# A change to a kernel

A Trainium2 kernel in raw Bass. Each change is traced through the code before it is run; then its result is given, and at the end why.

## The inputs

From the reference program:

~~~python
kernel_name = 'mk_adaln_d1_jaxref_r8_c681f4'
~~~

The reference program's inputs, by name, type and shape:

~~~text
L0_attn_x: float32 [8, 512, 128]
L0_attn_w_qkv: float32 [384, 128]
L0_attn_w_out: float32 [128, 128]
L0_attn_b_out: float32 [128]
L0_ffn_k0: bool [256, 512]
L0_ffn_k1: bool [512, 512]
L0_ffn_k2: bool [512, 128]
L0_ffn_s0: float32 []
L0_ffn_s1: float32 []
L0_ffn_s2: float32 []
L0_c: float32 [8, 128]
L0_wmod: float32 [128, 768]
~~~

## The kernel

This version passes the check below. Parts that the changes do not touch are left out, as marked.

~~~python
from contextlib import ExitStack
import concourse.bass as bass
from concourse import mybir
F32 = mybir.dt.float32
BF16 = mybir.dt.bfloat16
U8 = mybir.dt.uint8
ALU = mybir.AluOpType
ACT = mybir.ActivationFunctionType
AX_X = mybir.AxisListType.X
P = 128
B = 8
S = 512
D = 128
H = 16
HD = D // H
QUAD = 4
NQ = H // QUAD
TB = S // P
HALF = 2 * S
F = 512
KC = F // P
PARTS = 3
# ... lines 23 to 29 stand in the diff
F_RING = 2
LAG = 2
def before(kinds, n, h):
    return sum(PATHS[m][k] in kinds for m in range(H) for k in range(2) if (m, k) <= (n, h))
N_D = before("D", H, 0)
N_A = before("A", H, 0)
N_V = before("V", H, 0)
# ... lines 37 to 52 stand in the diff
            return ctx.enter_context(nc.sbuf_tensor(name, shape, dt))
        def sem(name):
            return ctx.enter_context(nc.semaphore(name))
        Z = ctx.enter_context(nc.psum_tensor("Z", [P, 2, HALF], F32))
        SA = ctx.enter_context(nc.psum_tensor("SA", [P, 2, S], F32))
        OP = ctx.enter_context(nc.psum_tensor("OP", [P, S], F32))
        MB = ctx.enter_context(nc.psum_tensor("MB", [P, S], F32))
        MB4 = MB[:, :].rearrange("p (t d) -> p t d", t=TB)
        QH = sb("QH", [P, H, S], BF16)
        KH = sb("KH", [P, H, S], BF16)
        prob = sb("prob", [P, P_RING, TB * S])
# ... lines 64 to 68 left out
        SQ = sb("SQ", [P, PARTS, S], BF16)
        SK = sb("SK", [P, PARTS, S], BF16)
        rem = sb("rem", [P, 2, S])
        mx = sb("mx", [P, 2, QUAD * TB])
        ms = sb("ms", [QUAD * TB, P])
        mrem = sb("mrem", [QUAD * TB, P])
        mp = sb("mp", [QUAD * TB, PARTS, P], BF16)
        OT = sb("OT", [P, 2, S])
        num = sb("num", [P, S])
        den = sb("den", [P, S])
        xa = sb("xa", [P, TB, D])
# ... lines 80 to 86 stand in the diff
        h2T = sb("h2T", [P, S])
        hid = [sb("hid0", [P, KC, S]), sb("hid1", [P, KC, S])]
        y = sb("y", [P, TB, D])
        wq = sb("wq", [P, D])
        wk = sb("wk", [P, D])
        wv = sb("wv", [P, D])
        wo = sb("wo", [P, D])
        W0 = sb("W0", [P, F])
# ... lines 95 to 104 stand in the diff
        st2 = sb("st2", [P, TB, 6])
        mv2 = sb("mv2", [P, TB, 2])
        rs2 = sb("rs2", [P, TB])
        epst = sb("epst", [P, 1])
        stage = prob[:, 0, :]
        w_rows = stage[:, 0:4 * D].rearrange("p (k d) -> p k d", k=4)
        wm = stage[:, 512:512 + 6 * D]
        cT = stage[:, 1280:1280 + B]
        csil = stage[:, 1296:1296 + B]
        c_rows = stage[0:B, 1408:1408 + D]
# ... lines 115 to 131 stand in the diff
        s_zv = sem("s_zv")
        s_cv = sem("s_cv")
        s_q1 = sem("s_q1")
        s_cp = sem("s_cp")
        s_ln = sem("s_ln")
        s_p = sem("s_p")
# ... lines 138 to 143 stand in the diff
        s_qk = [sem(f"s_qk{g}") for g in range(NQ)]
        s_ot = sem("s_ot")
# ... lines 146 to 154 stand in the diff
        s_xa = sem("s_xa")
        s_xb = sem("s_xb")
        s_st1 = sem("s_st1")
        s_mv1 = sem("s_mv1")
        s_ln1 = sem("s_ln1")
        s_rs1 = sem("s_rs1")
        s_xn = sem("s_xn")
# ... lines 162 to 171 left out
        def need(eng, s, n):
            if not isinstance(n, int) or n > 0:
                eng.wait_ge(s, n)
# ... lines 175 to 177 left out
        def z_taken(eng, b, n, h):
            kind = PATHS[n][h]
            s, per = {"D": (s_cv, N_D), "A": (s_za, N_A), "V": (s_zv, N_V)}[kind]
            need(eng, s, b * per + before(kind, n, h))
        def cubic_ready(eng, b, n, h):
            if PATHS[n][h] == "D":
# ... lines 184 to 192 stand in the diff
                for b in range(B - 2, B + 2):
                    body(b)
            return run
        def col(i, b):
            return mod[:, i, bass.ds(b, 1)]
# ... lines 198 to 226 stand in the diff
            prev = misc_prev(b, i)
            if prev and not second:
                need(pe, s_taken[prev[0]], prev[1] + 1)
            if name == "hT":
# ... lines 231 to 276 stand in the diff
                if n == H:
                    b, n = b + 1, 0
                if not live(b):
# ... lines 280 to 286 left out
                for t in range(2):
                    k0_ = (2 * h + t) * P
                    mm = nc.tensor.matmul(Z[:, h, t * S:(t + 1) * S], KH[:, n, k0_:k0_ + P], QH[:, n, :],
                                          start=True, stop=True)
                mm.then_inc(s_z, 1)
            def logits(n, qts):
                beta, g = (b, n // QUAD + 2) if n < 8 else (b + 1, n // QUAD - 2)
                if not live(beta):
# ... lines 295 to 306 stand in the diff
                beta, g = (b, q) if q >= 0 else (b - 1, q + NQ)
                if not live(beta):
                    return
# ... lines 310 to 313 left out
                for j in range(QUAD):
                    hh = QUAD * g + j
                    mm = nc.tensor.matmul(OP[32 * j:32 * j + 2 * HD, :], Vq[:, tb, hh, :],
                                          prob[:, hh % P_RING, tb * S:(tb + 1) * S],
                                          start=(tb == 0), stop=(tb == TB - 1), skip_group_check=True)
                mm.then_inc(s_pv, 1)
            for n in range(H):
                logits(n, (0, 1))
# ... lines 322 to 335 stand in the diff
            pe_setup(pe)
# ... lines 337 to 348 stand in the diff
                    return
                need(act, s_z, 2 * H * b + 2 * n + h + 1)
                if PATHS[n][h] == "D":
                    i = before("D", n, h)
# ... lines 353 to 359 left out
            def log_of(n):
                beta, m = (b, n - 1) if n else (b - 1, H - 1)
                if live(beta):
                    cubic_ready(act, beta, m, 0)
                    cubic_ready(act, beta, m, 1)
                    nc.scalar.activation(cub[:, m % F_RING], cub[:, m % F_RING], ACT.Ln, scale=-1.0,
                                         bias=2.0).then_inc(s_ln, 1)
            def exp_of(n):
# ... lines 368 to 395 stand in the diff
                        act.wait_ge(s_gat[g], b * NQ * QUAD * 16)
                    nc.scalar.activation(den[:, :], den[:, :], ACT.Ln).then_inc(s_dln, 1)
                if at(8, 0, b - 1):
                    act.wait_ge(s_dln, b)
                    nc.scalar.activation(den[:, :], den[:, :], ACT.Exp, scale=-1.0).then_inc(s_dinv, 1)
                if at(9, 0, b + 2):
                    act.wait_ge(s_mv1, b + 3)
                    need(act, s_xn, b + 2)
                    nc.scalar.activation(rs1[:, :], mv1[:, :, 1], ACT.Ln, bias=epst[:, 0:1]).then_inc(s_ln1, 1)
                if at(9, 1, b + 2):
                    act.wait_ge(s_ln1, b + 3)
# ... lines 407 to 411 left out
                if at(14, 0, b - 1):
                    act.wait_ge(s_ln2, b)
                    nc.scalar.activation(rs2[:, :], rs2[:, :], ACT.Exp, scale=-0.5).then_inc(s_rs2, 1)
# ... lines 415 to 420 left out
                misc(n, 1)
        @block.scalar
        def _(act):
# ... lines 424 to 473 stand in the diff
                    return
                if PATHS[n][h] == "D":
                    i = before("D", n, h)
                    need(dve, s_sq, b * N_D + i)
                    need(dve, s_p, H * b + n + 1 - F_RING)
                    nc.vector.scalar_tensor_tensor(cub[:, n % F_RING, h, :], sq[:, (i - 1) % 2, :], 3.0, Z[:, h, :],
                                                   ALU.add, ALU.mult).then_inc(s_cv, 1)
# ... lines 481 to 485 left out
            def maxima(n, qts):
                beta, g = (b, n // QUAD + 2) if n < 8 else (b + 1, n // QUAD - 2)
                if not live(beta):
                    return
                j = n % QUAD
# ... lines 491 to 505 stand in the diff
                    .then_inc(s_taken[name], 1)
# ... lines 507 to 528 stand in the diff
                    beta, g = (b, q) if q >= 0 else (b - 1, q + NQ)
                    if live(beta):
                        i = NQ * beta + g
                        dve.wait_ge(s_pv, QUAD * (i + 1))
                        need(dve, s_gat[g % 2], (2 * beta + g // 2) * 2 * QUAD * 16)
                        nc.vector.tensor_copy(OT[:, g % 2, :], OP[:, :]).then_inc(s_ot, 1)
                if at(6, 0, b + 2):
                    dve.wait_ge(s_xa, 16 * (b + 3))
                    for t in range(TB):
                        bn = nc.vector.bn_stats(st1[:, t, :], xa[:, t, :])
                    bn.then_inc(s_st1, 1)
                if at(7, 1, b + 2):
                    dve.wait_ge(s_st1, b + 3)
                    need(dve, s_xn, b + 2)
                    apart(dve, b)
# ... lines 544 to 555 stand in the diff
                    need(dve, s_x1n, b - 1)
                    nc.vector.tensor_tensor(x1[:, :, :], MB4, xb[:, :, :], ALU.add).then_inc(s_taken["x1"], 1)
                if at(11, 0, b - 1):
                    dve.wait_ge(s_taken["x1"], b)
                    for t in range(TB):
                        bn = nc.vector.bn_stats(st2[:, t, :], x1[:, t, :])
                    bn.then_inc(s_st2, 1)
                if at(12, 0, b - 1):
                    dve.wait_ge(s_st2, b)
                    need(dve, s_x1n, b - 1)
                    apart(dve, b)
# ... lines 567 to 583 stand in the diff
                    nc.vector.tensor_tensor(y[:, :, :], MB4, x1k[:, :, :], ALU.add).then_inc(s_taken["y"], 1)
            for n in range(H):
                from_z(n, 0)
# ... lines 587 to 594 stand in the diff
            batches(lambda b: dve_batch(dve, b))(nc.vector)
        def pool_setup(pool):
            nc.gpsimd.memset(ident[:, :], 0.0).then_inc(s_id, 1)
            pool.wait_ge(s_id, 1)
            nc.gpsimd.affine_select(out=ident[:, :], in_=ident[:, :], compare_op=ALU.not_equal, fill=1.0, base=0,
# ... lines 600 to 606 stand in the diff
                    return
                i = before("AV", n, h)
                if PATHS[n][h] == "A":
# ... lines 610 to 614 left out
                nc.gpsimd.tensor_tensor(cc, zz, zz, ALU.mult).then_inc(s_q1, 1)
# ... lines 616 to 620 left out
            def normalise(beta, src, mv, rs, dst, s_rs, s_free, s_done, free):
# ... lines 622 to 624 left out
                for t in range(TB):
                    last = nc.gpsimd.tensor_scalar(dst[:, t, :], src[:, t, :], mv[:, t, 0:1], rs[:, t:t + 1],
                                                   ALU.subtract, ALU.mult)
                last.then_inc(s_done, 1)
            def v_in(beta, g):
                if live(beta):
                    i = NQ * beta + g
                    pool.wait_ge(s_taken["v"], beta + 1)
                    need(pool, s_pv, QUAD * (i + 1 - NQ))
                    apart(pool, beta)
                    hs = slice(QUAD * g, QUAD * (g + 1))
                    nc.gpsimd.tensor_copy(Vq[:, :, hs, 0:HD], Vn[:, :, hs, :]).then_inc(s_vq, 1)
# ... lines 637 to 644 stand in the diff
                        nc.gpsimd.tensor_scalar(dst[:, 1, :], rem[:, i, :], 1.0, 0.0, ALU.mult, ALU.add)\
                            .then_inc(s_part2, 1)
# ... lines 647 to 657 stand in the diff
                        pool.wait_ge(s_mp, k + 1)
                        nc.gpsimd.tensor_tensor(mrem[:, :], ms[:, :], mp[:, 0, :], ALU.subtract)\
                            .then_inc(s_mp, 1)
                        pool.wait_ge(s_mp, k + 2)
                        apart(pool, b)
                        nc.gpsimd.tensor_scalar(mp[:, 1, :], mrem[:, :], 1.0, 0.0, ALU.mult, ALU.add).then_inc(s_mp, 1)
                        pool.wait_ge(s_mp, k + 3)
                        nc.gpsimd.tensor_tensor(mp[:, 2, :], mrem[:, :], mp[:, 1, :], ALU.subtract)\
                            .then_inc(s_mp, 1)
                if at(8, 1, b - 1):
# ... lines 668 to 673 stand in the diff
                    pool.wait_ge(s_taken["x1"], b - 1)
                    need(pool, s_taken["y"], b - 2)
                    apart(pool, b)
                    nc.gpsimd.tensor_scalar(x1k[:, :, :], x1[:, :, :], 1.0, 0.0, ALU.mult, ALU.add).then_inc(s_x1k, 1)
# ... lines 678 to 691 left out
        @block.gpsimd
        def _(pool):
# ... lines 694 to 727 stand in the diff
                beta, gg = (b, g + 1) if g < NQ - 1 else (b + 1, 0)
                if live(beta):
                    sp_need(sp, b, s_mp, 4 * (NQ * beta + gg + 1))
# ... lines 731 to 736 stand in the diff
                beta, gg = (b, g - 2) if g >= 2 else (b - 1, g + 2)
# ... lines 738 to 744 stand in the diff
                        sp.dma_start(den[r:r + HD, :], OT[32 * j + HD:32 * j + 2 * HD, gg % 2, :]).then_inc(s_gat[gg % 2], 16)
                if g == 3 and live(b - 2):
                    sp_need(sp, b, s_taken["y"], b - 1)
                    sp.dma_start(out_t[:, bass.ds((b - 2) * TB, TB), :], y[:, :, :]).then_inc(s_out, 16)
        @block.sync
        def _(sp):
            sp_setup(sp)
            batches(lambda b: sp_batch(sp, b))(nc.sync)
            sp.wait_ge(s_out, 16 * B)
# ... lines 754 to 766 left out
        args.append(nc.dram_tensor(name, a.shape, mybir.dt.from_np(a.dtype), kind="ExternalInput").ap())
# ... lines 768 to 771 left out
~~~

## The check

Each version is built for the chip and then run in the instruction-level simulator with its race detector on. The run must end, and the outputs must be finite and agree with the reference within bounds. A version can fail by a data race, a semaphore race, a deadlock, NaN or inf, wrong values, a read of memory that it has not written, or a refusal by the build. The simulator fills memory that was never written with NaN and refuses most reads of bytes that still belong to an earlier tile. The race detector takes semaphore waits and drains, with what follows from them, as order. Queue order serves between TensorE's matmuls and transposes, except in the row-tile case below; on another engine it does not order a compute instruction's write after an earlier compute instruction's read, whatever the distance. It also counts as data races, when nothing orders them, two engines on one PSUM bank and 32-partition quadrant, reads included; two matmuls from different row tiles of one tiling mode into one bank and quadrant; and two Pool instructions in which different Q7 cores both read or both write the same 16 partitions, the cores being counted from each operand's start partition. A wait on an engine's compute instruction covers its earlier compute instructions. Most reads of SBUF or PSUM bytes last written under another tensor's name are refused, padding included.

## Change 1, to the kernel above

~~~diff
--- before.py
+++ after.py
@@ -23,7 +23,7 @@
 NROW = PARTS * PARTS * HD
 MROW = 96
 EPS = 1e-5
-LOADS = 11
+E_DMAS = PARTS + 1
 SCALE = HD ** -0.5
 PATHS = [("D", "D") for n in range(H)]
 P_RING = 8
@@ -37,16 +37,19 @@
 N_P = N_A + N_V
 assert N_D % 2 == 0 and N_P % 2 == 0
 MISC = [
-    (0, 0, "hT", 1), (0, 1, "mT0", 0), (1, 0, "q", 1), (2, 0, "k", 1), (3, 0, "h2T", -2), (3, 1, "l0_0", -2),
-    (4, 0, "l0_1", -2), (4, 1, "mT1", 0), (5, 0, "l0_2", -2), (5, 1, "l0_3", -2), (6, 0, "l1_0", -2),
-    (7, 0, "l1_1", -2), (8, 1, "mT2", 0), (9, 0, "l1_2", -2), (10, 0, "proj", -1), (10, 1, "x1", -1),
-    (11, 0, "l1_3", -2), (12, 0, "v", 1), (12, 1, "mT3", 1), (13, 0, "l2", -2), (14, 0, "y", -2),
+    (0, "hT", 1), (1, "q", 1), (2, "k", 1), (3, "h2T", -2), (4, "l0_0", -2), (5, "l0_1", -2), (6, "l0_2", -2),
+    (7, "l0_3", -2), (8, "l1_0", -2), (9, "l1_1", -2), (10, "x1", -1), (11, "l1_2", -2), (12, "l1_3", -2),
+    (13, "v", 1), (14, "y", -2),
 ]
-LONG = ("l1_0", "l1_1", "l1_2", "l1_3", "l2")
+LONG = ("l1_0", "l1_1", "l1_2", "l1_3", "y")
+STEP = {name: step for step, name, _ in MISC}
 def live(beta):
     return not isinstance(beta, int) or 0 <= beta < B
 def adaln_block(nc, x, w_qkv, w_out, b_out, k0, k1, k2, s0, s1, s2, c, wmod, out):
     x_t = x.rearrange("b (t p) d -> p (b t) d", p=P)
+    parts_q = nc.dram_tensor("parts_q", (NQ, PARTS, QUAD * HD, S), BF16, kind="Internal").ap()
+    parts_k = nc.dram_tensor("parts_k", (NQ, PARTS, QUAD * HD, S), BF16, kind="Internal").ap()
+    gate_rows = nc.dram_tensor("gate_rows", (B, 3 * D), F32, kind="Internal").ap()
     out_t = out.rearrange("b (t p) d -> p (b t) d", p=P)
     with ExitStack() as ctx:
         def sb(name, shape, dt=F32):
@@ -80,7 +83,11 @@
         xn = sb("xn", [P, TB, D])
         hT = sb("hT", [P, S])
         xb = sb("xb", [P, TB, D])
-        z12 = sb("z12", [P, S])
+        woG = sb("woG", [P, D])
+        W2G = sb("W2G", [P, KC, D])
+        gA = sb("gA", [P, 2 * D])
+        gB = sb("gB", [P, D])
+        one = sb("one", [1, P])
         x1 = sb("x1", [P, TB, D])
         x1k = sb("x1k", [P, TB, D])
         x1n = sb("x1n", [P, TB, D])
@@ -95,10 +102,8 @@
         W1 = sb("W1", [P, KC, F])
         W2 = sb("W2", [P, KC, D])
         ident = sb("ident", [P, P])
-        mod = sb("mod", [P, 8, B])
-        gtmp = sb("gtmp", [P, 3, B])
+        mod = sb("mod", [P, 4, B])
         sv = sb("sv", [P, 3])
-        bo = sb("bo", [P, 1])
         st1 = sb("st1", [P, TB, 6])
         mv1 = sb("mv1", [P, TB, 2])
         rs1 = sb("rs1", [P, TB])
@@ -115,17 +120,41 @@
         c_exp = stage[0:B, 1536:1536 + D]
         c_inv = stage[0:B, 1664:1664 + D]
         c_sil = stage[0:B, 1792:1792 + D]
+        side = prob[0:B, 2, :]
+        g_in = side[:, 0:2 * D]
+        g_sign = side[:, 256:256 + 2 * D]
+        g_abs = side[:, 512:512 + 2 * D]
+        g_row = side[:, 768:768 + 3 * D]
+        bo8 = side[:, 1280:1280 + D]
         k_u8 = prob[:, 1, :].bitcast(U8)
         k0u = k_u8[:, 0:2 * F].rearrange("p (a n) -> p a n", a=2)
         k1u = k_u8[:, 1024:1024 + KC * F].rearrange("p (a n) -> p a n", a=KC)
         k2u = k_u8[:, 4096:4096 + KC * D].rearrange("p (a n) -> p a n", a=KC)
-        s_ld = sem("s_ld")
+        ld_c = sem("ld_c")
+        ld_w = sem("ld_w")
+        ld_s = sem("ld_s")
+        ld_k = sem("ld_k")
         s_id = sem("s_id")
         s_apart = sem("s_apart")
-        s_su_pe = sem("s_su_pe")
-        s_su_v = sem("s_su_v")
-        s_su_a = sem("s_su_a")
-        s_su_g = sem("s_su_g")
+        s_eps = sem("s_eps")
+        s_cexp = sem("s_cexp")
+        s_silu = sem("s_silu")
+        s_csT = sem("s_csT")
+        s_csil = sem("s_csil")
+        s_wT = sem("s_wT")
+        s_wcp = sem("s_wcp")
+        s_modp = sem("s_modp")
+        s_mod = sem("s_mod")
+        s_gate = sem("s_gate")
+        s_gw = sem("s_gw")
+        s_sv = sem("s_sv")
+        s_wts = sem("s_wts")
+        s_W0 = sem("s_W0")
+        s_gA = sem("s_gA")
+        s_gB = sem("s_gB")
+        s_wog = sem("s_wog")
+        s_w2g = sem("s_w2g")
+        s_parts = sem("s_parts")
         s_z = sem("s_z")
         s_sq = sem("s_sq")
         s_za = sem("s_za")
@@ -138,6 +167,7 @@
         s_pv = sem("s_pv")
         s_a = sem("s_a")
         s_mx = sem("s_mx")
+        s_mt = sem("s_mt")
         s_ms = sem("s_ms")
         s_mp = sem("s_mp")
         s_mrow = [sem(f"s_mrow{g}") for g in range(NQ)]
@@ -146,9 +176,8 @@
         s_gat = [sem(f"s_gat{g}") for g in range(2)]
         s_vq = sem("s_vq")
         s_one = sem("s_one")
-        s_ones_k = sem("s_ones_k")
-        s_made = {m[2]: sem("made_" + m[2]) for m in MISC}
-        s_taken = {m[2]: sem("taken_" + m[2]) for m in MISC}
+        s_made = {m[1]: sem("made_" + m[1]) for m in MISC}
+        s_taken = {m[1]: sem("taken_" + m[1]) for m in MISC}
         s_part1 = sem("s_part1")
         s_part2 = sem("s_part2")
         s_part3 = sem("s_part3")
@@ -184,9 +213,11 @@
                 need(eng, s_cv, b * N_D + before("D", n, h))
             else:
                 need(eng, s_cp, b * N_P + before("AV", n, h))
+        def quad_before(b, n):
+            return (b, n // QUAD + 1) if n // QUAD < NQ - 1 else (b + 1, 0)
         def batches(body):
             def run(eng):
-                for b in range(-2, 3):
+                for b in range(-1, 3):
                     body(b)
                 with eng.Fori(3, B - 2) as b:
                     body(b)
@@ -198,29 +229,32 @@
         block = ctx.enter_context(nc.Block())
         def pe_setup(pe):
             pe.wait_ge(s_id, 2)
-            pe.wait_ge(s_ld, LOADS * 16)
+            pe.wait_ge(s_silu, 3)
+            nc.tensor.transpose(MB[:, 0:B], c_sil, ident[0:B, 0:B]).then_inc(s_csT, 1)
+            pe.wait_ge(ld_w, 3 * 16)
             for i in range(4):
-                mm = nc.tensor.transpose(MB4[:, i, :], w_rows[:, i, :], ident[:, :])
-            mm.then_inc(s_su_pe, 1)
-            pe.wait_ge(s_su_v, 9)
-            nc.tensor.transpose(MB[:, 0:B], c_sil, ident[0:B, 0:B]).then_inc(s_su_pe, 1)
-            pe.wait_ge(s_su_v, 10)
-            for i in range(6):
-                mm = nc.tensor.matmul(MB[:, 64 + i * B:64 + (i + 1) * B], wm[:, i * D:(i + 1) * D], csil,
+                mm = nc.tensor.transpose(SA[:, 0, i * D:(i + 1) * D], w_rows[:, i, :], ident[:, :])
+            mm.then_inc(s_wT, 1)
+            pe.wait_ge(s_csil, 1)
+            for n, i in enumerate((0, 1, 3, 4)):
+                nc.tensor.matmul(MB[:, 64 + n * B:64 + (n + 1) * B], wm[:, i * D:(i + 1) * D], csil,
+                                 start=True, stop=True)
+            for n, i in enumerate((2, 5)):
+                mm = nc.tensor.matmul(SA[0:B, 1, n * D:(n + 1) * D], csil, wm[:, i * D:(i + 1) * D],
                                       start=True, stop=True)
-            mm.then_inc(s_su_pe, 1)
-            pe.wait_ge(s_su_v, 19)
-            pe.wait_ge(s_one, 3)
-            pe.wait_ge(s_ones_k, 1)
+            mm.then_inc(s_modp, 1)
+            pe.wait_ge(s_mod, 1)
+            pe.wait_ge(s_wcp, 1)
+            pe.wait_ge(s_gate, 1)
         def misc_prev(b, i):
             while True:
                 i, b = (i - 1, b) if i else (len(MISC) - 1, b - 1)
-                if live(b + MISC[i][3]):
-                    return MISC[i][2], b + MISC[i][3]
+                if live(b + MISC[i][2]):
+                    return MISC[i][1], b + MISC[i][2]
                 if isinstance(b, int) and b < -2:
                     return None
         def misc_product(pe, b, i, second=False):
-            _, _, name, off = MISC[i]
+            _, name, off = MISC[i]
             beta = b + off
             if not live(beta):
                 return
@@ -231,46 +265,50 @@
                 pe.wait_ge(s_xn, beta + 1)
                 for t in range(TB):
                     mm = nc.tensor.transpose(MB4[:, t, :], xn[:, t, :], ident[:, :])
-            elif name[:2] == "mT":
-                g = int(name[2])
-                need(pe, s_mx, 64 * beta + 16 * ((g + 1) % NQ if name != "mT3" else 0) + 16)
-                gg = (g + 1) % NQ
-                mm = nc.tensor.transpose(MB[0:QUAD * TB, 0:P], mx[:, gg % 2, :], ident[:, :])
             elif name in "qk":
                 pe.wait_ge(s_taken["hT"], beta + 1)
                 mm = nc.tensor.matmul(MB[:, :], (wq if name == "q" else wk)[:, :], hT[:, :], start=True, stop=True)
             elif name == "v":
                 for t in range(TB):
                     mm = nc.tensor.matmul(MB4[:, t, :], hT[:, t * P:(t + 1) * P], wv[:, :], start=True, stop=True)
-            elif name == "proj":
+            elif name == "x1":
                 pe.wait_ge(s_att, beta + 1)
-                mm = nc.tensor.matmul(MB[:, :], wo[:, :], num[:, :], start=True, stop=True)
-            elif name == "x1":
-                pe.wait_ge(s_taken["proj"], beta + 1)
+                pe.wait_ge(s_wog, beta + 1)
                 for t in range(TB):
-                    mm = nc.tensor.transpose(MB4[:, t, :], z12[:, t * P:(t + 1) * P], ident[:, :])
+                    nc.tensor.matmul(MB4[:, t, :], num[:, t * P:(t + 1) * P], woG[:, :], start=True, stop=False)
+                    mm = nc.tensor.matmul(MB4[:, t, :], one[:, :], gA[0:1, D:2 * D], start=False, stop=True)
             elif name == "h2T":
                 pe.wait_ge(s_x1n, beta + 1)
                 for t in range(TB):
                     mm = nc.tensor.transpose(MB4[:, t, :], x1n[:, t, :], ident[:, :])
             elif name[:2] == "l0":
                 pe.wait_ge(s_taken["h2T"], beta + 1)
+                if isinstance(beta, int) and beta == 0:
+                    pe.wait_ge(s_wts, 2)
+                    pe.wait_ge(s_W0, 2)
                 m = int(name[3])
                 mm = nc.tensor.matmul(MB[:, :], W0[:, m * P:(m + 1) * P], h2T[:, :], start=True, stop=True)
-            elif name in LONG:
-                layer = int(name[1])
+            elif name[:2] == "l1":
                 if not second:
                     for m in range(KC):
-                        pe.wait_ge(s_taken[f"l{layer - 1}_{m}"], beta + 1)
+                        pe.wait_ge(s_taken[f"l0_{m}"], beta + 1)
+                m = int(name[3])
                 for kc in range(KC // 2, KC) if second else range(KC // 2):
-                    w = W2[:, kc, :] if layer == 2 else W1[:, kc, int(name[3]) * P:(int(name[3]) + 1) * P]
-                    mm = nc.tensor.matmul(MB[:, :], w, hid[layer - 1][:, kc, :], start=(kc == 0), stop=(kc == KC - 1))
+                    mm = nc.tensor.matmul(MB[:, :], W1[:, kc, m * P:(m + 1) * P], hid[0][:, kc, :],
+                                          start=(kc == 0), stop=(kc == KC - 1))
                 if not second:
                     return
             elif name == "y":
-                pe.wait_ge(s_taken["l2"], beta + 1)
-                for t in range(TB):
-                    mm = nc.tensor.transpose(MB4[:, t, :], z12[:, t * P:(t + 1) * P], ident[:, :])
+                if not second:
+                    pe.wait_ge(s_w2g, beta + 1)
+                    for m in range(KC):
+                        pe.wait_ge(s_taken[f"l1_{m}"], beta + 1)
+                for t in range(TB // 2, TB) if second else range(TB // 2):
+                    for kc in range(KC):
+                        mm = nc.tensor.matmul(MB4[:, t, :], hid[1][:, kc, t * P:(t + 1) * P], W2G[:, kc, :],
+                                              start=(kc == 0), stop=(kc == KC - 1))
+                if not second:
+                    return
             mm.then_inc(s_made[name], 1)
         def pe_batch(pe, b):
             def scores(b, n, h):
@@ -295,12 +333,21 @@
                     return
                 hh = QUAD * g + n % QUAD
                 if n % QUAD == 0 and qts[0] == 0:
-                    need(pe, s_qk[g], (beta + 1) * 2 * PARTS * PARTS * 16)
+                    need(pe, s_qk[g], (beta + 1) * E_DMAS * 16)
                 for qt in qts:
                     i = 64 * beta + TB * hh + qt
                     need(pe, s_mx, i - 1)
+                    if n % QUAD == 0 and qt == TB - 1:
+                        need(pe, s_ms, NQ * beta + g)
                     nc.tensor.matmul(SA[:, qt % 2, :], QH[0:MROW, hh, qt * P:(qt + 1) * P], KH[0:MROW, hh, :],
                                      start=True, stop=True).then_inc(s_a, 1)
+            def maxima_across(n):
+                beta, g = quad_before(b, n)
+                if n % QUAD or not live(beta):
+                    return
+                follows = n != 8 or live(b + 1)
+                pe.wait_ge(s_mx, TB * H * beta + TB * QUAD * (g + 1) + (2 if follows else 0))
+                nc.tensor.transpose(SA[0:QUAD * TB, 1, 0:P], mx[:, g % 2, :], ident[:, :]).then_inc(s_mt, 1)
             def with_v(n):
                 q = (n - LAG) // QUAD - 1
                 tb = (n - LAG) % QUAD
@@ -322,14 +369,16 @@
                 with_v(n)
                 misc_at(pe, b, n, 0)
                 scores(b, n + 1, 0)
-                logits(n, (2, 3))
+                logits(n, (2,))
+                maxima_across(n)
+                logits(n, (3,))
                 misc_at(pe, b, n, 1)
                 scores(b, n + 1, 1)
         def misc_at(pe, b, n, place):
             for i, m in enumerate(MISC):
-                if m[:2] == (n, place):
+                if m[0] == n and not place:
                     misc_product(pe, b, i)
-                elif place and m[0] == n and m[2] in LONG:
+                elif m[0] == n and m[1] in LONG:
                     misc_product(pe, b, i, second=True)
         @block.tensor
         def _(pe):
@@ -337,12 +386,14 @@
             batches(lambda b: pe_batch(pe, b))(nc.tensor)
         def act_setup(act):
             nc.scalar.preload_act_table_set("natural_log_exp_and_others")
-            act.wait_ge(s_ld, LOADS * 16)
-            nc.scalar.activation(c_exp, c_rows, ACT.Exp, scale=-1.0).then_inc(s_su_a, 1)
-            act.wait_ge(s_su_v, 1)
-            act.wait_ge(s_one, 2)
-            ones = KH[MROW:MROW + PARTS, :, :]
-            nc.scalar.activation(ones, ones, ACT.Identity, bias=1.0).then_inc(s_ones_k, 1)
+            act.wait_ge(ld_c, 16)
+            nc.scalar.activation(c_exp, c_rows, ACT.Exp, scale=-1.0).then_inc(s_cexp, 1)
+            act.wait_ge(s_eps, 1)
+            act.wait_ge(s_mv1, 1)
+            nc.scalar.activation(rs1[:, :], mv1[:, :, 1], ACT.Ln, bias=epst[:, 0:1]).then_inc(s_ln1, 1)
+            act.wait_ge(s_ln1, 1)
+            nc.scalar.activation(rs1[:, :], rs1[:, :], ACT.Exp, scale=-0.5).then_inc(s_rs1, 1)
+            act.wait_ge(s_mod, 3)
         def act_batch(act, b):
             def from_z(n, h):
                 if not live(b) or PATHS[n][h] == "V":
@@ -368,28 +419,31 @@
                 beta, m = (b, n - 1) if n else (b - 1, H - 1)
                 if live(beta):
                     need(act, s_ln, H * beta + m + 1)
+                    if isinstance(beta, int) and beta == 0 and m == 0:
+                        act.wait_ge(s_wts, 2)
+                        act.wait_ge(s_W0, 2)
+                        act.wait_ge(s_gw, 16)
                     need(act, s_pv, QUAD * (NQ * beta + m // QUAD - 1))
                     nc.scalar.activation(prob[:, m % P_RING, :], cub[:, m % F_RING].rearrange("p a n -> p (a n)"),
                                          ACT.Exp, scale=-1.0).then_inc(s_p, 1)
             def misc(n, place):
                 def at(step, where, beta):
                     return (n, place) == (step, where) and live(beta)
-                if at(0, 0, b + 1):
+                if at(STEP["hT"], 1, b + 1):
                     act.wait_ge(s_made["hT"], b + 2)
                     need(act, s_made["v"], b + 1)
                     nc.scalar.activation(hT[:, :], MB[:, :], ACT.Identity, scale=col(1, b + 1), bias=col(0, b + 1))\
                         .then_inc(s_taken["hT"], 1)
-                for i, (step, name, dst) in enumerate(((1, "q", SQ), (2, "k", SK))):
-                    if at(step, 0, b + 1):
+                for name, dst in (("q", SQ), ("k", SK)):
+                    if at(STEP[name], 1, b + 1):
                         act.wait_ge(s_made[name], b + 2)
-                        for g in range(NQ):
-                            need(act, s_qk[g], (b + 1) * 2 * PARTS * PARTS * 16)
+                        need(act, s_parts, (b + 1) * 2 * PARTS * 16)
                         nc.scalar.activation(dst[:, 0, :], MB[:, :], ACT.Copy, scale=SCALE if name == "q" else 1.0)\
                             .then_inc(s_part1, 1)
-                if at(3, 0, b - 2):
+                if at(STEP["h2T"], 1, b - 2):
                     act.wait_ge(s_made["h2T"], b - 1)
                     need(act, s_made["l0_3"], b - 2)
-                    nc.scalar.activation(h2T[:, :], MB[:, :], ACT.Identity, scale=col(4, b - 2), bias=col(3, b - 2))\
+                    nc.scalar.activation(h2T[:, :], MB[:, :], ACT.Identity, scale=col(3, b - 2), bias=col(2, b - 2))\
                         .then_inc(s_taken["h2T"], 1)
                 if at(7, 1, b - 1):
                     for g in range(2):
@@ -424,50 +478,65 @@
             act_setup(act)
             batches(lambda b: act_batch(act, b))(nc.scalar)
         def dve_setup(dve):
-            nc.vector.memset(epst[:, :], EPS).then_inc(s_su_v, 1)
-            nc.vector.memset(OP[:, :], 0.0)
-            dve.wait_ge(s_ld, LOADS * 16)
-            nc.vector.tensor_tensor(W0[:, :], k0u[:, 0, :], k0u[:, 1, :], ALU.subtract).then_inc(s_su_v, 1)
-            nc.vector.tensor_scalar(W1[:, :, :], k1u, 2.0, -1.0, ALU.mult, ALU.add)
-            nc.vector.tensor_scalar(W2[:, :, :], k2u, 2.0, -1.0, ALU.mult, ALU.add)
-            dve.wait_ge(s_su_v, 2)
-            nc.vector.tensor_scalar(W0[:, :], W0[:, :], 2.0, None, ALU.mult).then_inc(s_su_v, 1)
-            dve.wait_ge(s_su_a, 1)
-            nc.vector.tensor_scalar(c_exp, c_exp, 1.0, None, ALU.add).then_inc(s_su_v, 1)
-            dve.wait_ge(s_su_v, 4)
-            nc.vector.reciprocal(c_inv, c_exp).then_inc(s_su_v, 1)
-            dve.wait_ge(s_su_v, 5)
-            nc.vector.tensor_tensor(c_sil, c_rows, c_inv, ALU.mult).then_inc(s_su_v, 1)
-            dve.wait_ge(s_su_pe, 1)
+            nc.vector.memset(epst[:, :], EPS).then_inc(s_eps, 1)
+            dve.wait_ge(s_xa, 16)
+            for t in range(TB):
+                bn = nc.vector.bn_stats(st1[:, t, :], xa[:, t, :])
+            bn.then_inc(s_st1, 1)
+            dve.wait_ge(s_st1, 1)
+            for t in range(TB):
+                bn = nc.vector.bn_aggr(mv1[:, t, :], st1[:, t, :])
+            bn.then_inc(s_mv1, 1)
+            dve.wait_ge(s_cexp, 1)
+            nc.vector.tensor_scalar(c_exp, c_exp, 1.0, None, ALU.add).then_inc(s_silu, 1)
+            dve.wait_ge(s_silu, 1)
+            nc.vector.reciprocal(c_inv, c_exp).then_inc(s_silu, 1)
+            dve.wait_ge(s_silu, 2)
+            nc.vector.tensor_tensor(c_sil, c_rows, c_inv, ALU.mult).then_inc(s_silu, 1)
+            dve.wait_ge(s_rs1, 1)
+            for t in range(TB):
+                last = nc.vector.tensor_scalar(xn[:, t, :], xa[:, t, :], mv1[:, t, 0:1], rs1[:, t:t + 1],
+                                               ALU.subtract, ALU.mult)
+            last.then_inc(s_xn, 1)
+            dve.wait_ge(s_csT, 1)
+            nc.vector.tensor_copy(csil, MB[:, 0:B]).then_inc(s_csil, 1)
+            dve.wait_ge(s_wT, 1)
             for i, w in enumerate((wq, wk)):
                 nc.vector.tensor_copy(w[:, :].rearrange("p (g d j) -> p g d j", g=NQ, d=HD),
-                                      MB4[:, i, :].rearrange("p (g j d) -> p g d j", g=NQ, d=HD))\
-                    .then_inc(s_su_v, 1)
-            nc.vector.tensor_copy(wv[:, :], MB4[:, 2, :])
-            nc.vector.tensor_copy(wo[:, :], MB4[:, 3, :]).then_inc(s_su_v, 1)
-            dve.wait_ge(s_su_pe, 2)
-            nc.vector.tensor_copy(csil, MB[:, 0:B]).then_inc(s_su_v, 1)
-            dve.wait_ge(s_su_pe, 3)
-            M6 = MB[:, 64:64 + 6 * B].rearrange("p (i b) -> p i b", i=6)
-            nc.vector.tensor_copy(mod[:, 0:6, :], M6).then_inc(s_su_v, 1)
-            dve.wait_ge(s_su_v, 11)
-            for i in (1, 4):
-                nc.vector.tensor_scalar(mod[:, i, :], mod[:, i, :], 1.0, None, ALU.add)
-            for n, i in enumerate((2, 5)):
-                nc.vector.tensor_scalar(gtmp[:, 0, :], mod[:, i, :], 0.0, 2.0, ALU.is_ge, ALU.mult)
-                nc.vector.tensor_scalar(gtmp[:, 1, :], mod[:, i, :], -1.0, None, ALU.mult).then_inc(s_su_v, 1)
-                dve.wait_ge(s_su_v, 12 + 3 * n)
-                nc.vector.tensor_tensor(gtmp[:, 2, :], gtmp[:, 1, :], mod[:, i, :], ALU.max).then_inc(s_su_v, 1)
-                dve.wait_ge(s_su_v, 13 + 3 * n)
-                nc.vector.tensor_scalar(gtmp[:, 2, :], gtmp[:, 2, :], 0.25, None, ALU.max)
-                nc.vector.tensor_scalar(gtmp[:, 0, :], gtmp[:, 0, :], -1.0, None, ALU.add).then_inc(s_su_v, 1)
-                dve.wait_ge(s_su_v, 14 + 3 * n)
-                nc.vector.tensor_tensor(mod[:, i, :], gtmp[:, 0, :], gtmp[:, 2, :], ALU.mult).then_inc(s_su_g, 1)
-                dve.wait_ge(s_su_g, n + 1)
-            nc.vector.tensor_scalar(mod[:, 5, :], mod[:, 5, :], sv[:, 2:3], None, ALU.mult)
-            nc.vector.tensor_scalar(mod[:, 6, :], mod[:, 2, :], bo[:, 0:1], None, ALU.mult).then_inc(s_su_v, 1)
-            nc.vector.tensor_scalar(sv[:, 0:2], sv[:, 0:2], 2.0, None, ALU.mult).then_inc(s_su_v, 1)
-            dve.wait_ge(s_su_v, 19)
+                                      SA[:, 0, i * D:(i + 1) * D].rearrange("p (g j d) -> p g d j", g=NQ, d=HD))
+            nc.vector.tensor_copy(wv[:, :], SA[:, 0, 2 * D:3 * D])
+            nc.vector.tensor_copy(wo[:, :], SA[:, 0, 3 * D:4 * D]).then_inc(s_wcp, 1)
+            dve.wait_ge(s_modp, 1)
+            M4 = MB[:, 64:64 + 4 * B].rearrange("p (i b) -> p i b", i=4)
+            nc.vector.tensor_copy(mod[:, :, :], M4).then_inc(s_mod, 1)
+            dve.wait_ge(s_mod, 1)
+            for i in (1, 3):
+                nc.vector.tensor_scalar(mod[:, i, :], mod[:, i, :], 1.0, None, ALU.add).then_inc(s_mod, 1)
+            nc.vector.tensor_copy(g_in, SA[0:B, 1, 0:2 * D]).then_inc(s_gate, 1)
+        def dve_gates(dve):
+            dve.wait_ge(s_gate, 1)
+            nc.vector.tensor_scalar(g_sign, g_in, 0.0, 2.0, ALU.is_ge, ALU.mult)
+            nc.vector.tensor_scalar(g_abs, g_in, -1.0, None, ALU.mult).then_inc(s_gate, 1)
+            dve.wait_ge(s_gate, 2)
+            nc.vector.tensor_tensor(g_abs, g_abs, g_in, ALU.max).then_inc(s_gate, 1)
+            dve.wait_ge(s_gate, 3)
+            nc.vector.tensor_scalar(g_abs, g_abs, 0.25, None, ALU.max)
+            nc.vector.tensor_scalar(g_sign, g_sign, -1.0, None, ALU.add).then_inc(s_gate, 1)
+            dve.wait_ge(s_gate, 4)
+            nc.vector.tensor_tensor(g_sign, g_sign, g_abs, ALU.mult).then_inc(s_gate, 1)
+            dve.wait_ge(s_gate, 5)
+            dve.wait_ge(ld_s, 4 * 16)
+            nc.vector.tensor_scalar(g_row[:, 0:D], g_sign[:, 0:D], 1.0, None, ALU.mult)
+            nc.vector.tensor_tensor(g_row[:, D:2 * D], g_sign[:, 0:D], bo8, ALU.mult)
+            nc.vector.tensor_scalar(g_row[:, 2 * D:3 * D], g_sign[:, D:2 * D], sv[0:B, 2:3], None, ALU.mult)\
+                .then_inc(s_gate, 1)
+            nc.vector.tensor_scalar(sv[:, 0:2], sv[:, 0:2], 2.0, None, ALU.mult).then_inc(s_sv, 1)
+            nc.vector.memset(OP[:, :], 0.0)
+            dve.wait_ge(s_sv, 1)
+            dve.wait_ge(ld_k, 3 * 16)
+            nc.vector.tensor_tensor(W0[:, :], k0u[:, 0, :], k0u[:, 1, :], ALU.subtract).then_inc(s_W0, 1)
+            dve.wait_ge(s_W0, 1)
+            nc.vector.tensor_scalar(W0[:, :], W0[:, :], 2.0, None, ALU.mult).then_inc(s_W0, 1)
         def dve_batch(dve, b):
             def from_z(n, h):
                 if not live(b) or PATHS[n][h] == "A":
@@ -491,15 +560,22 @@
                 for qt in qts:
                     need(dve, s_a, 64 * beta + TB * (QUAD * g + j) + qt + 1)
                     if j == 0 and qt == 0:
-                        gg = (g + 2) % NQ
-                        name = f"mT{(gg - 1) % NQ}"
-                        need(dve, s_made[name], beta if g < 2 else beta + 1)
+                        need(dve, s_mt, NQ * beta + g - 1)
                     nc.vector.tensor_reduce(mx[:, g % 2, j * TB + qt:j * TB + qt + 1], SA[:, qt % 2, :], AX_X, ALU.max)\
                         .then_inc(s_mx, 1)
+            def take_maxima(n):
+                beta, g = quad_before(b, n)
+                if n % QUAD or not live(beta):
+                    return
+                i = NQ * beta + g
+                dve.wait_ge(s_mt, i + 1)
+                need(dve, s_mp, 4 * i)
+                nc.vector.tensor_scalar(ms[:, :], SA[0:QUAD * TB, 1, 0:P], -1.0, -1.0, ALU.mult, ALU.add)\
+                    .then_inc(s_ms, 1)
             def relu_of(name, beta):
                 layer, m = int(name[1]), int(name[3])
                 dve.wait_ge(s_made[name], beta + 1)
-                last = "l1_3" if layer == 0 else "l2"
+                last = "l1_3" if layer == 0 else "y"
                 if m == 0:
                     need(dve, s_made[last], beta)
                 nc.vector.tensor_scalar(hid[layer][:, m, :], MB[:, :], sv[:, layer:layer + 1], 0.0, ALU.mult, ALU.max)\
@@ -507,22 +583,14 @@
             def misc(n, place):
                 def at(step, where, beta):
                     return (n, place) == (step, where) and live(beta)
-                for g, (step, beta) in enumerate(((0, b), (4, b), (8, b), (12, b + 1))):
-                    if at(step, 1, beta):
-                        gg = (g + 1) % NQ
-                        dve.wait_ge(s_made[f"mT{g}"], beta + 1)
-                        need(dve, s_mp, 4 * (NQ * beta + gg))
-                        nc.vector.tensor_scalar(ms[:, :], MB[0:QUAD * TB, 0:P], -1.0, -1.0, ALU.mult, ALU.add)\
-                            .then_inc(s_taken[f"mT{g}"], 1)
-                for i, (step, name, src, scale) in enumerate(((1, "q", SQ, SCALE), (2, "k", SK, 1.0))):
+                for i, (step, name, src, scale) in enumerate(((STEP["q"], "q", SQ, SCALE), (STEP["k"], "k", SK, 1.0))):
                     if at(step, 1, b + 1):
                         dve.wait_ge(s_part1, 2 * (b + 1) + i + 1)
                         need(dve, s_part3, 2 * b + i + 1)
                         nc.vector.scalar_tensor_tensor(rem[:, i, :], MB[:, :], scale, src[:, 0, :],
                                                        ALU.mult, ALU.subtract).then_inc(s_taken[name], 1)
-                for step, where, name in ((3, 1, "l0_0"), (4, 0, "l0_1"), (5, 0, "l0_2"), (5, 1, "l0_3"),
-                                          (6, 1, "l1_0"), (7, 1, "l1_1"), (9, 1, "l1_2"), (11, 1, "l1_3")):
-                    if at(step, where, b - 2):
+                for step, name, _ in MISC:
+                    if name[:2] in ("l0", "l1") and at(step, 1, b - 2):
                         relu_of(name, b - 2)
                 if n % QUAD == (LAG + QUAD - 1) % QUAD and place == 1:
                     q = (n - LAG) // QUAD - 1
@@ -544,12 +612,7 @@
                     for t in range(TB):
                         bn = nc.vector.bn_aggr(mv1[:, t, :], st1[:, t, :])
                     bn.then_inc(s_mv1, 1)
-                if at(10, 0, b - 1):
-                    dve.wait_ge(s_made["proj"], b)
-                    need(dve, s_made["y"], b - 2)
-                    nc.vector.tensor_scalar(z12[:, :], MB[:, :], col(2, b - 1), col(6, b - 1), ALU.mult, ALU.add)\
-                        .then_inc(s_taken["proj"], 1)
-                if at(10, 1, b - 1):
+                if at(STEP["x1"], 1, b - 1):
                     dve.wait_ge(s_made["x1"], b)
                     dve.wait_ge(s_xb, 16 * b)
                     need(dve, s_x1k, b - 1)
@@ -567,17 +630,12 @@
                     for t in range(TB):
                         bn = nc.vector.bn_aggr(mv2[:, t, :], st2[:, t, :])
                     bn.then_inc(s_mv2, 1)
-                if at(13, 1, b - 2):
-                    dve.wait_ge(s_made["l2"], b - 1)
-                    need(dve, s_made["x1"], min(b, B) if isinstance(b, int) else b)
-                    nc.vector.tensor_scalar(z12[:, :], MB[:, :], col(5, b - 2), None, ALU.mult)\
-                        .then_inc(s_taken["l2"], 1)
-                if at(12, 0, b + 1):
+                if at(STEP["v"], 1, b + 1):
                     dve.wait_ge(s_made["v"], b + 2)
                     need(dve, s_vq, NQ * (b + 1))
                     nc.vector.tensor_copy(Vn[:, :, :, :].rearrange("p t h d -> p t (h d)"), MB4)\
                         .then_inc(s_taken["v"], 1)
-                if at(14, 0, b - 2):
+                if at(STEP["y"], 1, b - 2):
                     dve.wait_ge(s_made["y"], b - 1)
                     need(dve, s_x1k, b - 1)
                     need(dve, s_out, 16 * (b - 2))
@@ -587,8 +645,11 @@
                 maxima(n, (0, 1))
                 misc(n, 0)
                 from_z(n, 1)
+                take_maxima(n)
                 maxima(n, (2, 3))
                 misc(n, 1)
+                if n == 5 and isinstance(b, int) and b == -1:
+                    dve_gates(dve)
         @block.vector
         def _(dve):
             dve_setup(dve)
@@ -600,7 +661,14 @@
                                     pattern=[[-1, P]], channel_multiplier=1).then_inc(s_id, 1)
             for t in (QH, KH):
                 nc.gpsimd.memset(t[:, :, :].bitcast(F32), 0.0).then_inc(s_one, 1)
+            pool.wait_ge(s_one, 2)
+            nc.gpsimd.memset(KH[MROW:MROW + PARTS, :, :], 1.0).then_inc(s_one, 1)
+            pool.wait_ge(s_one, 3)
             nc.gpsimd.memset(Vq[:, :, :, HD:2 * HD], 1.0).then_inc(s_one, 1)
+            nc.gpsimd.memset(one[:, :], 1.0).then_inc(s_one, 1)
+            pool.wait_ge(ld_k, 3 * 16)
+            nc.gpsimd.tensor_scalar(W1[:, :, :], k1u, 2.0, -1.0, ALU.mult, ALU.add).then_inc(s_wts, 1)
+            nc.gpsimd.tensor_scalar(W2[:, :, :], k2u, 2.0, -1.0, ALU.mult, ALU.add).then_inc(s_wts, 1)
         def pool_batch(pool, b):
             def from_z(n, h):
                 if not live(b) or PATHS[n][h] == "D":
@@ -637,8 +705,8 @@
             def misc(n, place):
                 def at(step, where, beta):
                     return (n, place) == (step, where) and live(beta)
-                for i, (step, dst) in enumerate(((2, SQ), (3, SK))):
-                    if at(step, 0, b + 1):
+                for i, (name, dst) in enumerate((("q", SQ), ("k", SK))):
+                    if at(STEP[name] + 1, 0, b + 1):
                         k = 2 * (b + 1) + i + 1
                         pool.wait_ge(s_taken["qk"[i]], b + 2)
                         apart(pool, b)
@@ -647,11 +715,11 @@
                         pool.wait_ge(s_part2, k)
                         nc.gpsimd.tensor_tensor(dst[:, 2, :], rem[:, i, :], dst[:, 1, :], ALU.subtract)\
                             .then_inc(s_part3, 1)
-                for g, (step, beta) in enumerate(((1, b), (5, b), (9, b), (13, b + 1))):
-                    if at(step, 0, beta):
-                        gg = (g + 1) % NQ
+                if n % QUAD == 1 and place == 0:
+                    beta, gg = quad_before(b, n - 1)
+                    if live(beta):
                         k = 4 * (NQ * beta + gg)
-                        pool.wait_ge(s_taken[f"mT{g}"], beta + 1)
+                        pool.wait_ge(s_ms, NQ * beta + gg + 1)
                         need(pool, s_mrow[(gg - 1) % NQ], (beta + (gg > 0)) * PARTS * 16)
                         apart(pool, b)
                         nc.gpsimd.tensor_scalar(mp[:, 0, :], ms[:, :], 1.0, 0.0, ALU.mult, ALU.add).then_inc(s_mp, 1)
@@ -668,6 +736,16 @@
                     pool.wait_ge(s_dinv, b)
                     nc.gpsimd.tensor_tensor(num[:, :], num[:, :], den[:, :], ALU.mult)\
                         .then_inc(s_att, 1)
+                if at(5, 1, b - 2):
+                    pool.wait_ge(s_gB, 16 * (b - 1))
+                    need(pool, s_made["y"], b - 2)
+                    for kc in range(KC):
+                        tt = nc.gpsimd.tensor_tensor(W2G[:, kc, :], W2[:, kc, :], gB[:, :], ALU.mult)
+                    tt.then_inc(s_w2g, 1)
+                if at(6, 1, b - 1):
+                    pool.wait_ge(s_gA, 16 * b)
+                    need(pool, s_made["x1"], b - 1)
+                    nc.gpsimd.tensor_tensor(woG[:, :], wo[:, :], gA[:, 0:D], ALU.mult).then_inc(s_wog, 1)
                 if at(10, 1, b + 2):
                     normalise(b + 2, xa, mv1, rs1, xn, s_rs1, s_made["hT"], s_xn, b + 2)
                 if at(0, 0, b - 2) :
@@ -694,34 +772,46 @@
             pool_setup(pool)
             batches(lambda b: pool_batch(pool, b))(nc.gpsimd)
         def sp_setup(sp):
-            sp.dma_start(w_rows[:, 0:3, :], w_qkv.rearrange("(k p) d -> p k d", p=P)).then_inc(s_ld, 16)
-            sp.dma_start(w_rows[:, 3, :], w_out).then_inc(s_ld, 16)
-            sp.dma_start(c_rows, c).then_inc(s_ld, 16)
-            sp.dma_start(wm, wmod).then_inc(s_ld, 16)
-            sp.dma_start(k0u, k0.rearrange("(a p) n -> p a n", p=P)).then_inc(s_ld, 16)
-            sp.dma_start(k1u, k1.rearrange("(a p) n -> p a n", p=P)).then_inc(s_ld, 16)
-            sp.dma_start(k2u, k2.rearrange("(a p) n -> p a n", p=P)).then_inc(s_ld, 16)
-            sp.dma_start(bo[:, :], b_out.rearrange("(d a) -> d a", a=1)).then_inc(s_ld, 16)
+            sp.dma_start(xa[:, :, :], x_t[:, 0:TB, :]).then_inc(s_xa, 16)
+            sp.dma_start(c_rows, c).then_inc(ld_c, 16)
+            sp.dma_start(w_rows[:, 0:3, :], w_qkv.rearrange("(k p) d -> p k d", p=P)).then_inc(ld_w, 16)
+            sp.dma_start(wm, wmod).then_inc(ld_w, 16)
+            sp.dma_start(w_rows[:, 3, :], w_out).then_inc(ld_w, 16)
             for i, s in enumerate((s0, s1, s2)):
-                sp.dma_start(sv[:, i:i + 1], s.partition_broadcast(P)).then_inc(s_ld, 16)
+                sp.dma_start(sv[:, i:i + 1], s.partition_broadcast(P)).then_inc(ld_s, 16)
+            sp.dma_start(bo8, b_out.partition_broadcast(B)).then_inc(ld_s, 16)
+            sp.dma_start(k0u, k0.rearrange("(a p) n -> p a n", p=P)).then_inc(ld_k, 16)
+            sp.dma_start(k1u, k1.rearrange("(a p) n -> p a n", p=P)).then_inc(ld_k, 16)
+            sp.dma_start(k2u, k2.rearrange("(a p) n -> p a n", p=P)).then_inc(ld_k, 16)
         def sp_need(sp, b, s, n):
             need(sp, s, n)
             apart(sp, b)
         def sp_batch(sp, b):
             for g in range(NQ):
+                if g == 1 and live(b + 1):
+                    sp_need(sp, b, s_qk[NQ - 1], (b + 1) * E_DMAS * 16)
+                    for i, (src, dst) in enumerate(((SQ, parts_q), (SK, parts_k))):
+                        for a in range(PARTS):
+                            if a != 1:
+                                sp_need(sp, b, s_part3 if a else s_part1, 2 * (b + 1) + i + 1)
+                            sp.dma_start(dst[:, a], src[:, a, :]).then_inc(s_parts, 16)
                 beta, gg = (b, NQ - 1) if g == 0 else (b + 1, g - 1)
                 if live(beta):
-                    sp_need(sp, b, s_part3, 2 * beta + 2)
+                    if g == 1:
+                        sp_need(sp, b, s_parts, (beta + 1) * 2 * PARTS * 16)
                     sp_need(sp, b, s_z, 2 * QUAD * (NQ * (beta - 1) + gg + 1))
                     if isinstance(beta, int) and beta == 0 and gg == 0:
-                        sp.wait_ge(s_one, 2)
-                    rows = slice(32 * gg, 32 * gg + 32)
+                        sp.wait_ge(s_one, 3)
                     heads = slice(QUAD * gg, QUAD * gg + QUAD)
                     for a in range(PARTS):
-                        for c_ in range(PARTS):
-                            r = (PARTS * a + c_) * HD
-                            sp.dma_start(QH[r:r + HD, heads, :], SQ[rows, a, :]).then_inc(s_qk[gg], 16)
-                            sp.dma_start(KH[r:r + HD, heads, :], SK[rows, c_, :]).then_inc(s_qk[gg], 16)
+                        r = a * PARTS * HD
+                        rows = parts_q[gg, a].rearrange("(d j) s -> d (j s)", d=HD)
+                        sp.dma_start(QH[r:r + PARTS * HD, heads, :], rows.partition_broadcast(PARTS)).then_inc(s_qk[gg], 16)
+                    rows = parts_k[gg].rearrange("c (d j) s -> (c d) (j s)", d=HD)
+                    sp.dma_start(KH[0:NROW, heads, :], rows.partition_broadcast(PARTS)).then_inc(s_qk[gg], 16)
+                if g == 2 and isinstance(b, int) and b == -1:
+                    sp.wait_ge(s_gate, 6)
+                    sp.dma_start(gate_rows, g_row).then_inc(s_gw, 16)
                 if g == 0 and live(b + 2):
                     sp_need(sp, b, s_xn, b + 2)
                     sp.dma_start(xa[:, :, :], x_t[:, bass.ds((b + 2) * TB, TB), :]).then_inc(s_xa, 16)
@@ -731,6 +821,14 @@
                     for a in range(PARTS):
                         sp.dma_start(QH[MROW + a:MROW + a + 1, QUAD * gg:QUAD * gg + QUAD, :], mp[:, a, :])\
                             .then_inc(s_mrow[gg], 16)
+                if g == 1 and live(b - 1):
+                    if isinstance(b, int) and b == 1:
+                        sp.wait_ge(s_gw, 16)
+                    sp_need(sp, b, s_made["x1"], b - 1)
+                    sp.dma_start(gA[:, :], gate_rows[bass.ds(b - 1, 1), 0:2 * D].partition_broadcast(P)).then_inc(s_gA, 16)
+                if g == 1 and live(b - 2):
+                    sp_need(sp, b, s_w2g, b - 2)
+                    sp.dma_start(gB[:, :], gate_rows[bass.ds(b - 2, 1), 2 * D:3 * D].partition_broadcast(P)).then_inc(s_gB, 16)
                 if g == 2 and live(b - 1):
                     sp_need(sp, b, s_taken["x1"], b - 1)
                     sp.dma_start(xb[:, :, :], x_t[:, bass.ds((b - 1) * TB, TB), :]).then_inc(s_xb, 16)
@@ -738,7 +836,7 @@
                 if live(beta):
                     sp_need(sp, b, s_ot, NQ * beta + gg + 1)
                     if gg == 0:
-                        sp_need(sp, b, s_made["proj"], beta)
+                        sp_need(sp, b, s_made["x1"], beta)
                     for j in range(QUAD):
                         r = 32 * gg + HD * j
                         sp.dma_start(num[r:r + HD, :], OT[32 * j:32 * j + HD, gg % 2, :]).then_inc(s_gat[gg % 2], 16)
~~~

### Trace

1. The diff, in order.
- Constants: `LOADS` goes, `E_DMAS = PARTS + 1` = 4 comes. `MISC` loses its place field, its mT entries, proj and l2. `STEP` is new.
- DRAM scratch: `parts_q`, `parts_k`, `gate_rows`. SBUF: `z12`, `gtmp`, `bo` go; `woG`, `W2G`, `gA`, `gB`, `one` come; `mod` shrinks to 4 columns. `side` lies in `prob` slot 2.
- Semaphores: the setup family is split up; `s_parts`, `s_mt` and the gate semaphores are new. `batches` starts at -1.
- PE: setup uses SA as well as MB; x1 and y become direct products with `woG`, `W2G`; `maxima_across` transposes into SA bank 1.
- ACT: setup, first-batch waits, `s_parts` in place of `s_qk` before part 0 is written.
- DVE: setup, `dve_gates`, `take_maxima`.
- Pool: ones rows, W1/W2, `W2G`, `woG`, steps from `STEP`.
- SP: loads, staging SQ/SK through DRAM, broadcast loads of QH/KH, gate DMAs.

2. Loads per head group. QH gets one DMA per `a` (3), KH one: 4 × 16 = 64 on `s_qk[gg]` per batch. PE needs `(beta + 1) * E_DMAS * 16`, which is 64, 128, up to 512 for batch 7. The counts agree. Rows: a QH broadcast fills 24 rows from `a*24`; KH fills 72. NROW = 3·3·8 = 72, so row r holds Q part r//24 and K part (r//8)%3. The old mapping `r = (3a+c)*8` is the same.

3. Are the batch -2 jobs lost? That trip loaded xa for batch 0, took its statistics and normalised it. Setup now does this with `s_xa`, `s_st1`, `s_mv1`, `s_ln1`, `s_rs1`, `s_xn`, one increment each. At b = -1, `s_xa` is awaited at 16·(b+3) = 32, and SP's load of batch 1 needs `s_xn` at 1. The counts continue correctly.

4. Setup overlays. `prob` slot 0 holds weights, slot 1 codes, slot 2 gates. ACT's first exp of batch 0 waits `s_wts` 2, `s_W0` 2 and `s_gw` 16; ACT setup waits `s_mod` 3, which follows `s_modp` and so PE's reads of slot 0. The overlay is free before exp writes it. `memset(OP)` stands before the `s_W0` increments on DVE, so a wait on those covers it.

5. Gates. `gate_rows` is written after `s_gate` 6; dve_gates increments it from 1 to 6 (setup one, then abs, max, add, mult, row). The gA load at b = 1 waits `s_gw` 16. The gA refill waits `s_made["x1"]` at b-1, after PE's read of the previous row and, through `s_wog`, after Pool's. gB waits `s_w2g` at b-2. `W2G` waits `s_made["y"]` at b-2 before rewriting. These close.

6. Maxima in SA bank 1. `maxima_across` waits `s_mx` at the count covering the quad just finished plus two maxima of the following quad. For b = 0, n = 0: quad_before gives (0, 1), so 64·0 + 16·2 + 2 = 34, which are the reads of qt 0 and 1 of g = 2. Bank 1 is then read out. The next bank-1 logits (qt 3) need `s_ms` at NQ·beta+g = 2; take_maxima for (0, 1) makes the second increment. Closed.

7. Can the staging write to `parts_q` overtake reads of the previous batch? SP waits `s_qk[NQ - 1]` at (b+1)·64, covering gg = 3. For gg 0 to 2 it then waits `s_part1`, which follows `s_made["q"]` at PE step 1. Before that, PE waited `s_qk[0]` and `s_qk[1]` in batch b-1 (n = 8, 12) and `s_qk[2]` at n = 0 of batch b. All old reads have landed, so this is ordered.

8. Does each staging DMA have its source written? The lines are `for a in range(PARTS): if a != 1: sp_need(sp, b, s_part3 if a else s_part1, 2 * (b + 1) + i + 1)` and then `sp.dma_start(dst[:, a], src[:, a, :]).then_inc(s_parts, 16)`. First trip, b = -1, i = 0:
- a = 0: wait `s_part1` ≥ 1, set by ACT's copy into `SQ[:, 0, :]`. Good.
- a = 1: no wait at all; the DMA reads `SQ[:, 1, :]`.
- a = 2: wait `s_part3` ≥ 1, then read `SQ[:, 2, :]`. Good.

9. Who writes `SQ[:, 1, :]`? Pool: `nc.gpsimd.tensor_scalar(dst[:, 1, :], rem[:, i, :], ...).then_inc(s_part2, 1)`, after `s_taken["q"]`, which DVE raises after waiting `s_part1`. So Pool's write comes causally after the very event SP waited on, by two more engines. Does any earlier SP wait imply `s_part2` ≥ 1? At b = -1, `s_qk[3]` is needed at 0, and `s_part1` stems from ACT alone. The wait on `s_part3`, which would cover it, comes only at a = 2, after the a = 1 DMA was issued. The body of `apart` is left out; no printed line gives it a tie to `s_part2`.

10. For K (i = 1): a = 0 waits `s_part1` ≥ 2, and a = 1 again has nothing for `SK[:, 1, :]`. The `s_part3` ≥ 1 reached earlier concerns SQ only. In a middle trip b = 3, the awaited `s_part1` is 9 for batch 4's Q; the part-1 write of that batch is the ninth `s_part2`, equally unawaited, so the DMA may take batch 3's part. The final staging trip is alike. The Trainium skill's DMA page says the ordering available is the completion semaphore, with the wait made by the issuing engine before it issues; here none is made for part 1.

11. Is the overlap real in time? After `s_part1`, DVE must compute `rem` over [128, 512] and Pool must then copy it, while SP issues the a = 1 DMA directly behind a = 0. At b = -1 the read thus probably meets bytes not yet written (NaN). The unordered pair of accesses exists on every schedule.

12. Forecast: the missing order between Pool's write of part 1 and SP's staging read is certain, twice a batch. With the race detector on, it should be reported as a data race; an unwritten or NaN read at b = -1 is the second possibility. The other traced places close.

Verdict before the run: it fails with a data race (chance of passing: 4 in 100).

### Result

The version read memory that it had not written, or went out of bounds.

~~~text
RuntimeError: Attempt to read data for sbuf tensor SQ (id: 14) accessed memory that's uninitialized
~~~

## Trying a fix

Steps 8 to 10 found it: the tensor SQ in the message is the source of SP's a = 1 staging DMA, which never waits for Pool's `s_part2`. SK has the same gap. The wait for part 1 must stand before that DMA.

~~~diff
--- before.py
+++ after.py
@@ -793,6 +793,5 @@
                     for i, (src, dst) in enumerate(((SQ, parts_q), (SK, parts_k))):
                         for a in range(PARTS):
-                            if a != 1:
-                                sp_need(sp, b, s_part3 if a else s_part1, 2 * (b + 1) + i + 1)
+                            sp_need(sp, b, (s_part1, s_part2, s_part3)[a], 2 * (b + 1) + i + 1)
                             sp.dma_start(dst[:, a], src[:, a, :]).then_inc(s_parts, 16)
                 beta, gg = (b, NQ - 1) if g == 0 else (b + 1, g - 1)
~~~

Every part now has its own wait. Pool raises `s_part2` once per tensor and batch, so count 2 * (b + 1) + i + 1 matches both Q and K. Pool makes all these increments in order, and it reaches this count before `s_part3`, which SP awaits anyway, so no new cycle arises. The remaining risk is a second fault hidden by the early stop, in the rewritten setup, the gates or the bank 1 maxima. Chance of passing: 83 in 100.

The patched version passed the check.

The pass confirms that the wait on `s_part2` closes the unwritten read and shows no second fault behind it; the patched version was not run on a chip. The patch is a cure and adds no more order than needed: each part waits for its own writer, and the a = 1 DMA may still go out before part 2 is done. One line serves Q and K, and nothing of the change is given up.

## Why change 1 failed

The rule that decides the case, that never-written memory may as a rule not be read, is the check's. The Trainium skill's DMA page says that DMA engines do not wait on semaphores and that any wait happens on the issuing sequencer before dispatch; a chip could stage garbage at b = -1 and the previous batch's part later (not run). Before the change, `sp_need(sp, b, s_part3, 2 * beta + 2)` stood ahead of all DMAs that read `SQ` and `SK`, and so covered every part.

The trace in hindsight. Steps 8 to 10 found the real lines and their counts hold. The wrong step is 12: "it should be reported as a data race; an unwritten or NaN read at b = -1 is the second possibility." It assumed that the race report comes ahead of the read check. Step 11 had already noted that the read "probably meets bytes not yet written". In the printed code b = -1 is the first trip that stages anything, and DVE plus Pool work stand between `s_part1` and Pool's write. The check refuses a read of never-written memory, so that ending deserved the first rank. The missing order is real in later batches too, where part 1 may still hold the previous batch's bytes; the patched version's wait on `s_part2` supplies it there as well.

To carry over. When a staging loop skips the wait for one part of a buffer, find that part's writer and check that a wait issued before that DMA covers it. If the first trip is also the buffer's first use, an unwritten read is the likelier report than a race.
